# A change to a kernel

A Trainium2 kernel in raw Bass. Each change is traced through the code before it is run; then its result is given, and at the end why.

## The inputs

From the reference program:

~~~python
kernel_name = 'mk_perceiver_d1_seqx_r2_2ac3cc'
~~~

The reference program's inputs, by name, type and shape:

~~~text
x: float32 [8, 64, 512]
ctx_1024: float32 [8, 512, 512]
L0_xattn_Wq: float32 [512, 512]
L0_xattn_bq: float32 [512]
L0_xattn_Wk: float32 [512, 512]
L0_xattn_bk: float32 [512]
L0_xattn_Wv: float32 [512, 512]
L0_xattn_bv: float32 [512]
L0_xattn_Wo: float32 [512, 512]
L0_xattn_bo: float32 [512]
L0_attn_w_qkv: float32 [512, 1536]
L0_attn_proj_matrix: float32 [16, 32, 128]
L0_attn_w_out: float32 [512, 512]
L0_attn_b_out: float32 [512]
L0_ffn_gate_w: float32 [16, 512]
L0_ffn_Wg: float32 [16, 1024, 512]
L0_ffn_Wu: float32 [16, 1024, 512]
L0_ffn_Wd: float32 [16, 512, 1024]
L0_ffn_Ws_g: float32 [1024, 512]
L0_ffn_Ws_u: float32 [1024, 512]
L0_ffn_Ws_d: float32 [512, 1024]
~~~

## The kernel

This version passes the check below. Parts that the changes do not touch are left out, as marked.

~~~python
from contextlib import ExitStack
import numpy as np
import concourse.bass as bass
from concourse import mybir
F32 = mybir.dt.float32
F32R = mybir.dt.float32r
U32 = mybir.dt.uint32
ALU = mybir.AluOpType
ACT = mybir.ActivationFunctionType
AX = mybir.AxisListType
P = 128
B, L, S, D = 8, 64, 512, 512
H, HD, FEAT = 16, 32, 128
E, CAP, FF = 16, 8, 1024
TOK = B * L
NT = TOK // P
KT = D // P
NS = S // P
NF = FF // P
HPT = P // HD
PAIRS = H // 2
SLOTS = B * CAP
KVW = 48
LGW = 96
EPS = 1e-5
BANK = 512
def perceiver_block(nc, x_d, ctx_d, wq_d, bq_d, wk_d, bk_d, wv_d, bv_d, wo_d, bo_d, wqkv_d, proj_d,
                    wout_d, bout_d, gate_d, wg_d, wu_d, wd_d, wsg_d, wsu_d, wsd_d, out_d):
    main = ExitStack()
    with main:
        def sb(stack, name, shape, dt=F32):
            return stack.enter_context(nc.sbuf_tensor(name, shape, dt))
        def sem(name):
            return main.enter_context(nc.semaphore(name))
# ... lines 35 to 38 left out
        xn_T = sb(main, "xn_T", [P, KT, TOK])
# ... lines 40 to 123 left out
        def qkv_cols(part):
            if part < 4:
                return slice(0, KT), slice(D + P * part, D + P * (part + 1))
            if part < 8:
                return slice(part - 4, part - 3), slice(2 * D, 3 * D)
            return slice(0, KT), slice(P * (part - 8), P * (part - 7))
        moe = ExitStack()
        ws_g = sb(moe, "ws_g", [P, KT, FF])
# ... lines 132 to 134 left out
        ws_d = sb(moe, "ws_d", [P, NF, D])
# ... lines 136 to 147 left out
        hid = sb(moe, "hid", [P, 2, BANK])
# ... lines 149 to 158 left out
        hid_T = sb(moe, "hid_T", [P, 2, KT, P])
# ... lines 160 to 168 left out
        w_g, w_u, w_d = (w_g0, w_g1), (w_u0, w_u1), (w_d0, w_d1)
        score_T = give[:].rearrange("p b l -> p (b l)")[0:E]
        moe.close()
        ps = main.enter_context(nc.psum_tensor("ps", [P, 8, BANK], F32))
        def bank(n):
            return ps[:, n, :]
# ... lines 175 to 179 left out
        wg_in, wu_in, wd_in = ([sem(f"{n}_in{i}") for i in range(2)] for n in ("wg", "wu", "wd"))
        wsg_in, wsu_in, wsd_in = sem("wsg_in"), sem("wsu_in"), sem("wsd_in")
# ... lines 182 to 211 left out
        g_ps, u_ps, gelu_done, hid_done = sem("g_ps"), sem("u_ps"), sem("gelu_done"), sem("hid_done")
        hidT_ps, hidT_done, down_ps, half_done, eo_done = (
            sem("hidT_ps"), sem("hidT_done"), sem("down_ps"), sem("half_done"), sem("eo_done"))
        eo_sent = [sem(f"eo_sent{i}") for i in range(2)]
        sx_done = sem("sx_done")
        y_ps, y_done, out_sent = sem("y_ps"), sem("y_done"), sem("out_sent")
        PROJ, TRANS, AV = (0, 1), ((2, 3), (5, 6)), 4
        SCORE = (5, 6, 7, 2, 5, 6, 7, 3)
        GROUP = PAIRS // 2
        FIRST_K = 4
        EARLY_V = 2
        LN_BANK, RES_BANK = (2, 4, 0), (0, 4)
        ATT_BANK = (0, 1, 2, 7)
        LIN_ORDER = [("p", 8, 0), ("k", 0, 0), ("k", 0, 1), ("p", 9, 0), ("k", 0, 2), ("k", 0, 3), ("p", 10, 0), ("p", 11, 0)]
# ... lines 226 to 230 left out
        def act_relus(u):
            return u % 2 == 0 or u >= NT * KT
        for t in range(NT):
            LIN_ORDER += [("q", 2 + t // 2, 2 * t % 4), ("q", 2 + t // 2, 2 * t % 4 + 1), ("att", 0, t)]
        LIN_ORDER += [("att", 1, t) for t in range(NT)]
        QKV_BY = [("dve",)] * 4 + [("act", "dve")] * 4 + [("dve",)] * 4
        QUARTER = FF // 4
        SHARED = [("s", t, q * QUARTER, QUARTER) for t in range(NT) for q in range(4)]
        ITEMS, REST = SHARED[:2], SHARED[2:]
        for e in range(E):
            ITEMS.append(("e", e))
            for _ in range(2 if e == E - 3 else 1 if 0 < e < E - 3 else 0):
                ITEMS.append(REST.pop(0))
        AT = {item: n for n, item in enumerate(ITEMS)}
        LAST = len(ITEMS) - 1
        Y_BANK = [n for n in range(8) if n not in (2 * (LAST % 2), 2 * (LAST % 2) + 1, 4 + LAST % 2, 6 + LAST % 2)]
        def eo_rows(e):
            halves = slice(0, SLOTS), slice(SLOTS, P)
            return halves[e % 2], halves[1 - e % 2]
        def width(n):
            return ITEMS[n][3] if ITEMS[n][0] == "s" else BANK
        def shared_before(n):
            return sum(item[0] == "s" for item in ITEMS[:n])
        def qkv_bank(n):
            return n % 4 if n < 8 else n - 4
        def qkv_count(n, who):
            return sum(who in by for by in QKV_BY[:n + 1])
        block = main.enter_context(nc.Block())
        @block.sync
        def _(sp):
# ... lines 261 to 282 left out
            sp.wait_ge(qkv_lo_pool, 2 * KT)
            sp.dma_start(ws_g[:], wsg_d).then_inc(wsg_in, 16)
            sp.wait_ge(kv_ps, NT * KT)
            sp.dma_start(ws_u[:], wsu_d).then_inc(wsu_in, 16)
            sp.dma_start(w_u0[:], wu_d[0]).then_inc(wu_in[0], 16)
            sp.dma_start(w_d0[:], wd_d[0]).then_inc(wd_in[0], 16)
            sp.dma_start(ws_d[:], wsd_d).then_inc(wsd_in, 16)
            sp.wait_ge(att_done, 2 * NT)
            sp.dma_start(w_g0[:], wg_d[0]).then_inc(wg_in[0], 16)
            def expert_load(kind, e):
                tiles, src, arrived, used = {"g": (w_g, wg_d, wg_in, g_ps), "u": (w_u, wu_d, wu_in, u_ps),
                                             "d": (w_d, wd_d, wd_in, down_ps)}[kind]
                if e >= 2:
                    sp.wait_ge(used, AT["e", e - 2] + 1)
                sp.dma_start(tiles[e % 2][:], src[e]).then_inc(arrived[e % 2], 16)
            for kind in "gud":
                expert_load(kind, 1)
# ... lines 300 to 307 left out
        def _(pool):
# ... lines 309 to 311 left out
            pool.iota(iota_p[:], [[0, 1]], base=0, channel_multiplier=1,
                      allow_small_or_imprecise_dtypes=True).then_inc(consts, 1)
            pool.wait_ge(consts, 4)
            for hh in range(HPT):
# ... lines 316 to 319 left out
            def add_row_bias(i, row_bias):
                pool.wait_ge(xn_done, NT * (i + 1))
                for t in range(NT):
                    pool.tensor_tensor(x[:, t, :], x[:, t, :], row_bias[:], ALU.add).then_inc(xbias_done, 1)
            for dt in range(KT):
                pool.wait_ge(w_hi, KT + dt + 1)
# ... lines 326 to 338 left out
            for part in range(4, 12):
                tiles, cols = qkv_cols(part)
                pool.wait_ge(qkv_hi_done, part + 1)
                pool.tensor_tensor(wqkv_lo[:, tiles, cols], w_qkv[:, tiles, cols],
                                   wqkv_hi[:, tiles, cols].bitcast(F32), ALU.subtract).then_inc(qkv_lo_pool, 1)
            pool.wait_ge(rows_in, 32)
            add_row_bias(1, bout_rows)
# ... lines 346 to 351 left out
        def _(act):
            def ln_std(k, tiles=range(NT)):
                for t in tiles:
                    act.wait_ge(stats_done, NT * k + t + 1)
                    act.activation(std[:, t:t + 1], var_eps[:, t:t + 1], ACT.Sqrt).then_inc(std_done, 1)
            def ln_copy(k):
                for dt in (0, 2):
                    act.wait_ge(xnT_ps, KT * k + dt + 1)
                    act.copy(xn_T[:, dt, :], bank(LN_BANK[k] + dt)).then_inc(xnT_act, 1)
            def xn_high(k):
                for dt in range(KT):
                    act.wait_ge(xnT_ps, KT * k + dt + 1)
                    act.copy(xn_hi[:, dt, :], bank(LN_BANK[k] + dt)).then_inc(xn_hi_done, 1)
            def ctx_high(b, par):
                act.wait_ge(ctx_in, b * 16)
                act.copy(ctx_hi[:, par], ctx_raw[:]).then_inc(ctx_hi_done, 1)
            def first_high():
                for dt in range(KT):
                    act.wait_ge(wk_in[dt], 16)
                    act.copy(wk_hi[:, dt], wk_raw[:, dt]).then_inc(w_hi, 1)
                    act.wait_ge(ctx0_in[dt], 16)
                    act.copy(ctx_hi[:, 0, dt], ctx_raw[:, dt]).then_inc(ctx_hi_done, 1)
            def v_out(b, st):
                act.wait_ge(v_ps, b * NS + st + 1)
                act.copy(v_s[:, st, :], bank(PROJ[st % 2])).then_inc(v_done, 1)
            def k_out(b, ht, first=False):
                act.wait_ge(k_ps, b * KT + ht + 1)
                act.activation(k_T[:, ht, :], bank(FIRST_K + ht if first else PROJ[ht % 2]), ACT.Identity,
                               bias=bias_k[:, ht:ht + 1], scale=1.0).then_inc(k_done, 1)
            def q_out(ht):
                act.wait_ge(q_ps, ht + 1)
                act.activation(q_T[:, ht, :], bank(2 + ht), ACT.Identity,
                               bias=bias_q_scaled[:, ht:ht + 1], scale=HD ** -0.5).then_inc(q_done, 1)
            def probs_T_out(b, tiles=range(KT)):
                for ht in tiles:
                    act.wait_ge(pT_ps, b * PAIRS + 2 * ht + 1)
                    act.copy(probs_T[:, ht % 2, 0].rearrange("p s c -> p (s c)"), bank(TRANS[ht % 2][0])).then_inc(pT_done[0], 1)
            def values_and_exponents(b, early=0):
                for g in range(2):
                    for i in range(GROUP):
                        p = GROUP * g + i
                        act.wait_ge(max_done, b * PAIRS + p + 1)
                        act.activation(probs[:, p, :], bank(SCORE[p]), ACT.Exp, bias=neg_max[:, p:p + 1], scale=1.0,
                                       accum_out=row_sum[:, p:p + 1]).then_inc(exp_done, 1)
                        if i >= 2 and 2 * g + i - 2 + early < NS:
                            v_out(b, 2 * g + i - 2 + early)
# ... lines 398 to 401 left out
            for dt in range(KT):
                act.copy(wv_hi[:, dt], wv_raw[:, dt]).then_inc(w_hi, 1)
            k_out(0, 0, first=True)
            k_out(0, 1, first=True)
# ... lines 406 to 408 left out
            for dt in range(KT):
                act.copy(wq_hi[:, dt], wq_raw[:, dt]).then_inc(w_hi, 1)
            act.wait_ge(wv_split, KT)
            v_out(0, 0)
# ... lines 413 to 421 left out
            values_and_exponents(0, EARLY_V)
            def step(b, par, more=True):
                if more:
                    ctx_high(b + 1, 1 - par)
                k_out(b, 0)
                k_out(b, 1)
                k_out(b, 2)
                probs_T_out(b - 1, (0, 1))
                k_out(b, 3)
                probs_T_out(b - 1, (2, 3))
                values_and_exponents(b)
# ... lines 433 to 437 left out
            def qkv_high(parts):
                for part in parts:
                    tiles, cols = qkv_cols(part)
                    act.copy(wqkv_hi[:, tiles, cols], w_qkv[:, tiles, cols]).then_inc(qkv_hi_done, 1)
            def heads_high(n, halves, ht):
                act.wait_ge(qkv_ps, n + 1)
                for pr in range(2):
                    rows = slice(64 * pr, 64 * (pr + 1))
                    act.copy(halves[rows, ht, pr, :], ps[rows, qkv_bank(n), :]).then_inc(high_done, 1)
            ln_std(1)
            act.wait_ge(x_done, NT)
# ... lines 449 to 480 left out
            for dt in (0, 2):
                act.wait_ge(attT_ps, dt + 1)
                act.copy(att_T[:, dt, :], bank(ATT_BANK[dt])).then_inc(attT_act, 1)
            ln_std(2)
            ln_copy(2)
            act.wait_ge(lsub_done, 1)
            act.activation(logit[:], logit[:], ACT.Exp).then_inc(lexp_done, 1)
            def item_gelu(n):
                act.wait_ge(g_ps, n + 1)
                w = width(n)
                act.activation(hid[:, n % 2, 0:w], ps[:, 2 * (n % 2), 0:w], ACT.Gelu).then_inc(gelu_done, 1)
            def send(n):
                if ITEMS[n][0] == "s":
                    return
                e = ITEMS[n][1]
                act.wait_ge(eo_done, e + 1)
                for b in range(B):
                    act.dma_start(eo_slot[CAP * e:CAP * (e + 1), b, :],
                                  eo[SLOTS * (e % 2) + CAP * b:SLOTS * (e % 2) + CAP * (b + 1), :]).then_inc(eo_sent[e % 2], 16)
            def item_out(n):
                act.wait_ge(hidT_ps, n + 1)
                w = width(n)
                act.copy(hid_T[:, n % 2].rearrange("p j c -> p (j c)")[:, 0:w], ps[:, 4 + n % 2, 0:w]).then_inc(hidT_done, 1)
                if 0 < n < LAST:
                    send(n - 1)
                if n == LAST:
                    act.wait_ge(down_ps, n + 1)
                    act.copy(hid[0:64, n % 2, :], ps[0:64, 6 + n % 2, :]).then_inc(last_done[0], 1)
                elif ITEMS[n][0] == "e":
                    e = ITEMS[n][1]
                    act.wait_ge(down_ps, n + 1)
                    if e >= 2:
                        act.wait_ge(eo_sent[e % 2], 16 * B * (e // 2))
                    mine, other = eo_rows(e)
                    act.copy(eo[mine, :], ps[other, 6 + n % 2, :]).then_inc(half_done, 1)
            item_gelu(0)
            item_gelu(1)
            for g in range(2 * KT):
                half = slice(32 * (g % 2), 32 * (g % 2 + 1))
                act.wait_ge(slot_ps, g + 1)
                act.copy(x_slot[:, g // 2, :, half].rearrange("p e (t s) -> p t e s", t=2),
                         bank(5 + 2 * (g % 2)).rearrange("p (t e s) -> p t e s", t=2, e=E)).then_inc(slot_done, 1)
            item_out(0)
            for n in range(2, LAST):
                item_gelu(n)
                item_out(n - 1)
            item_out(LAST - 1)
# ... lines 528 to 531 left out
        def _(dve):
            links = [0]
            def link(ins):
                links[0] += 1
                ins.then_inc(chain, 1)
                dve.wait_ge(chain, links[0])
            def ln_stats(t):
                link(dve.bn_stats(stats[:, t, :], x[:, t, :]))
                link(dve.bn_aggr(mean_var[:, t, :], stats[:, t, :]))
                dve.tensor_scalar(var_eps[:, t:t + 1], mean_var[:, t, 1:2], EPS, None, ALU.add).then_inc(stats_done, 1)
            def ln_rows(k, t, xn):
                r, v, w = rstd[:, t:t + 1], var_eps[:, t:t + 1], newton[:, t:t + 1]
                dve.wait_ge(std_done, NT * k + t + 1)
                link(dve.reciprocal(r, std[:, t:t + 1]))
                link(dve.scalar_tensor_tensor(out=w, in0=r, scalar=r, in1=v, op0=ALU.mult, op1=ALU.mult))
                link(dve.tensor_scalar(w, w, -0.5, 1.5, ALU.mult, ALU.add))
                link(dve.tensor_tensor(r, r, w, ALU.mult))
                dve.tensor_scalar(xn[:, t, :], x[:, t, :], mean_var[:, t, 0:1], r,
                                  ALU.subtract, ALU.mult).then_inc(xn_done, 1)
            def residual_ln(k, xn):
                for t in range(NT):
                    dve.wait_ge(xbias_done, NT * (k - 1) + t + 1)
                    dve.wait_ge(res_ps, NT * (k - 1) + t + 1)
                    dve.tensor_tensor(x[:, t, :], bank(RES_BANK[k - 1] + t), x[:, t, :], ALU.add).then_inc(x_done, 1)
                    dve.wait_ge(x_done, NT * (k - 1) + t + 1)
                    ln_stats(t)
                    ln_rows(k, t, xn)
            def ln_copy(k):
                for dt in (1, 3):
                    dve.wait_ge(xnT_ps, KT * k + dt + 1)
                    dve.tensor_copy(xn_T[:, dt, :], bank(LN_BANK[k] + dt)).then_inc(xnT_dve, 1)
            def xn_low(k, lo):
                for dt in range(KT):
                    dve.wait_ge(xn_hi_done, KT * k + dt + 1)
                    dve.tensor_tensor(lo[:, dt, :], bank(LN_BANK[k] + dt), xn_hi[:, dt, :].bitcast(F32),
                                      ALU.subtract).then_inc(xn_split, 1)
            def ctx_low(b, par):
                dve.wait_ge(ctx_hi_done, b + KT)
                dve.tensor_tensor(ctx_lo[:, par], ctx_raw[:], ctx_hi[:, par].bitcast(F32),
                                  ALU.subtract).then_inc(ctx_split, 1)
            def w_low(n, lo, raw, hi):
                dve.wait_ge(w_hi, n)
                dve.tensor_tensor(lo, raw, hi.bitcast(F32), ALU.subtract).then_inc(w_split, 1)
            def first_low():
                for dt in range(KT):
                    w_low(dt + 1, wk_lo[:, dt], wk_raw[:, dt], wk_hi[:, dt])
                    dve.wait_ge(ctx_hi_done, dt + 1)
                    dve.tensor_tensor(ctx_lo[:, 0, dt], ctx_raw[:, dt], ctx_hi[:, 0, dt].bitcast(F32),
                                      ALU.subtract).then_inc(ctx_split, 1)
            def q_out(ht):
                dve.wait_ge(q_ps, ht + 1)
                dve.tensor_scalar(q_T[:, ht, :], bank(2 + ht), bias_q[:, ht:ht + 1], HD ** -0.5,
                                  ALU.add, ALU.mult).then_inc(q_done, 1)
            def probs_T_out(b, tiles=range(KT)):
                for ht in tiles:
                    dve.wait_ge(pT_ps, b * PAIRS + 2 * ht + 2)
                    dve.tensor_copy(probs_T[:, ht % 2, 1].rearrange("p s c -> p (s c)"), bank(TRANS[ht % 2][1])).then_inc(pT_done[1], 1)
            def o_out(b):
                dve.wait_ge(o_ps, b * KT + KT)
                dve.tensor_tensor(o_T[:, :, bass.ds(b * L, L)],
                                  bank(AV)[:, 0:KT * L].rearrange("p (t l) -> p t l", l=L),
                                  bias_v[:].unsqueeze(2).to_broadcast([P, KT, L]), ALU.add).then_inc(o_done, 1)
            def normalise(b, p):
                dve.wait_ge(exp_done, b * PAIRS + p + 1)
                dve.reciprocal(row_inv[:, p:p + 1], row_sum[:, p:p + 1]).then_inc(inv_done, 1)
                dve.wait_ge(inv_done, b * PAIRS + p + 1)
                dve.tensor_scalar(probs[:, p, :], probs[:, p, :], row_inv[:, p:p + 1], None,
                                  ALU.mult).then_inc(prob_done, 1)
            def softmax(b):
                for g in range(2):
                    dve.wait_ge(score_ps, 2 * b + g + 1)
                    for i in range(GROUP):
                        p = GROUP * g + i
                        dve.tensor_reduce(neg_max[:, p:p + 1], bank(SCORE[p]), AX.X, ALU.max,
                                          negate=True).then_inc(max_done, 1)
                    for i in range(GROUP):
                        normalise(b, GROUP * g + i)
# ... lines 609 to 625 left out
            def step(b, par, more=True):
                if more:
                    ctx_low(b + 1, 1 - par)
                probs_T_out(b - 1)
                o_out(b - 1)
                softmax(b)
# ... lines 632 to 638 left out
            def qkv_low(part):
                tiles, cols = qkv_cols(part)
                dve.wait_ge(qkv_hi_done, part + 1)
                dve.tensor_tensor(wqkv_lo[:, tiles, cols], w_qkv[:, tiles, cols],
                                  wqkv_hi[:, tiles, cols].bitcast(F32), ALU.subtract).then_inc(qkv_lo_dve, 1)
            highs = [0]
            def heads_low(n, halves, ht):
                for pr in range(2):
                    rows, to = slice(64 * pr, 64 * (pr + 1)), slice(64 * (1 - pr), 64 * (2 - pr))
                    highs[0] += 1
                    dve.wait_ge(high_done, highs[0])
                    ins = dve.tensor_tensor(halves[to, ht, pr, :], ps[rows, qkv_bank(n), :],
                                            halves[rows, ht, pr, :].bitcast(F32), ALU.subtract)
                ins.then_inc(qkv_dve, 1)
# ... lines 653 to 669 left out
            for kind, i, r in LIN_ORDER:
                if kind in "kq":
# ... lines 672 to 675 left out
                    if act_relus(u):
                        dve.wait_ge(frelu_done, sum(act_relus(v) for v in range(u + 1)))
                        dve.scalar_tensor_tensor(out=dst, in0=exps[:, u % 3, :], scalar=1.0,
                                                 in1=relus[:, u % 3, :], op0=ALU.min,
                                                 op1=ALU.add).then_inc(feat_done, 1)
                    else:
                        link(dve.tensor_scalar(exps[:, u % 3, :], exps[:, u % 3, :], 1.0, None, ALU.min))
                        dve.scalar_tensor_tensor(out=dst, in0=bank(u % 3), scalar=0.0, in1=exps[:, u % 3, :],
                                                 op0=ALU.max, op1=ALU.add).then_inc(feat_done, 1)
                    u += 1
                elif kind == "p":
# ... lines 687 to 716 left out
            def over_experts(v):
                return v[:].unsqueeze(2).to_broadcast([P, NT, E])
            def item_hidden(n):
                dve.wait_ge(gelu_done, n + 1)
                dve.wait_ge(u_ps, n + 1)
                w = width(n)
                dve.tensor_tensor(hid[:, n % 2, 0:w], hid[:, n % 2, 0:w], ps[:, 2 * (n % 2) + 1, 0:w],
                                  ALU.mult).then_inc(hid_done, 1)
            def item_sum(n):
                kind, i = ITEMS[n][:2]
                if kind == "s":
                    if shared_before(n):
                        dve.wait_ge(sx_done, shared_before(n))
                    dve.wait_ge(down_ps, n + 1)
                    dve.tensor_tensor(x[:, i, :], bank(6 + n % 2), x[:, i, :], ALU.add).then_inc(sx_done, 1)
                elif n == LAST:
                    dve.wait_ge(down_ps, n + 1)
                    dve.tensor_copy(hid[64:P, n % 2, :], ps[64:P, 6 + n % 2, :]).then_inc(last_done[1], 1)
                else:
                    dve.wait_ge(half_done, i + 1)
                    mine, _ = eo_rows(i)
                    dve.tensor_tensor(eo[mine, :], ps[mine, 6 + n % 2, :], eo[mine, :], ALU.add).then_inc(eo_done, 1)
            dve.wait_ge(logit_ps, 1)
            got = ps[:, 6, 0:NT * LGW].rearrange("p (t c) -> p t c", t=NT)[:, :, 0:E]
# ... lines 741 to 758 left out
            own = ident[0:E, 0:E].unsqueeze(2).to_broadcast([E, E, SLOTS])
            def spread(src, dst):
                flat = src[:].rearrange("e b c -> e (b c)").unsqueeze(1).to_broadcast([E, E, SLOTS])
                dve.tensor_tensor(dst[0:E], flat, own, ALU.mult).then_inc(spread_done, 1)
            spread(top_f, spread_i)
            pick2 = pick[:].rearrange("p e s -> p (e s)")
# ... lines 765 to 767 left out
                dve.tensor_scalar(pick2[:, cols], bank(4 + i), iota_p[:, 0:1], None, ALU.is_equal).then_inc(pick_done, 1)
            spread(top_w, spread_w)
            item_hidden(0)
            item_hidden(1)
            dve.wait_ge(pick_done, 2)
            for i in range(2):
                dve.wait_ge(pick_ps, i + 3)
# ... lines 775 to 785 left out
            for i in range(2):
                dve.wait_ge(give_ps, i + 1)
                for par in range(2):
                    src = bank(5 + 2 * i).rearrange("p (b u l) -> p b u l", u=2, l=L).rearrange(
                        "p (t v) u l -> p t v u l", v=2)[:, :, par, par, :]
                    dst = give[:, 4 * i:4 * (i + 1), :].rearrange("p (t v) l -> p t v l", v=2)[:, :, par, :]
                    dve.tensor_copy(dst, src).then_inc(give_done, 1)
            dve.wait_ge(give_ps, 3)
            dve.tensor_copy(give_last[:].rearrange("p t c -> p (t c)"), bank(4)).then_inc(give_done, 1)
            for n in range(2, LAST):
                item_hidden(n)
                item_sum(n - 1)
            item_sum(LAST - 1)
            item_hidden(LAST)
            item_sum(LAST)
            dve.wait_ge(sx_done, len(SHARED))
            for t in range(NT):
                dve.wait_ge(y_ps, t + 1)
                dve.tensor_tensor(x[:, t, :], bank(Y_BANK[t]), x[:, t, :], ALU.add).then_inc(y_done, 1)
        @block.tensor
        def _(pe):
            def ln_transpose(k, xn):
                for t in range(NT):
                    pe.wait_ge(xn_done, NT * k + t + 1)
                    for dt in range(KT):
                        ins = pe.transpose(ps[:, LN_BANK[k] + dt, P * t:P * (t + 1)], xn[:, t, P * dt:P * (dt + 1)],
                                           ident[:])
                        if t == NT - 1:
                            ins.then_inc(xnT_ps, 1)
            def product3(dst, lhs, rhs):
                (l_hi, l_lo), (r_hi, r_lo) = lhs, rhs
                for dt in range(KT):
                    for i, (a, c) in enumerate(((l_hi, r_hi), (l_hi, r_lo), (l_lo, r_hi))):
                        ins = pe.matmul(dst, a(dt), c(dt), start=(dt == 0 and i == 0), stop=(dt == KT - 1 and i == 2))
                return ins
            def first_keys():
                for dt in range(KT):
                    pe.wait_ge(w_split, dt + 1)
                    pe.wait_ge(ctx_split, dt + 1)
                    for ht in range(KT):
                        cols = slice(P * ht, P * (ht + 1))
                        for i, (w, c) in enumerate(((wk_hi, ctx_hi), (wk_hi, ctx_lo), (wk_lo, ctx_hi))):
                            ins = pe.matmul(bank(FIRST_K + ht), w[:, dt, cols], c[:, 0, dt, :],
                                            start=(dt == 0 and i == 0), stop=(dt == KT - 1 and i == 2))
                        if dt == KT - 1:
                            ins.then_inc(k_ps, 1)
            def project_k(b, par, tiles=range(KT)):
                pe.wait_ge(ctx_split, b + KT)
                for ht in tiles:
                    if ht >= 2:
                        pe.wait_ge(k_done, b * KT + ht - 1)
                    else:
                        pe.wait_ge(v_done, b * NS + ht - 1)
                    cols = slice(P * ht, P * (ht + 1))
                    product3(bank(PROJ[ht % 2]),
                             (lambda dt: wk_hi[:, dt, cols], lambda dt: wk_lo[:, dt, cols]),
                             (lambda dt: ctx_hi[:, par, dt, :], lambda dt: ctx_lo[:, par, dt, :])).then_inc(k_ps, 1)
            def project_v(b, par, st, first=False):
                if st >= 2:
                    pe.wait_ge(v_done, b * NS + st - 1)
                elif first:
                    pe.wait_ge(wv_split, KT)
                else:
                    pe.wait_ge(k_done, b * KT + st + 3)
                cols = slice(P * st, P * (st + 1))
                product3(bank(PROJ[st % 2]),
                         (lambda dt: ctx_hi[:, par, dt, cols], lambda dt: ctx_lo[:, par, dt, cols]),
                         (lambda dt: wv_hi[:, dt, :], lambda dt: wv_lo[:, dt, :])).then_inc(v_ps, 1)
            def score_group(b, g):
                for t in range(2):
                    ht = 2 * g + t
                    for j in range(HPT):
                        rows, side = slice(HD * j, HD * (j + 1)), (j + t) % 2
                        ins = pe.matmul(ps[L * side:L * (side + 1), SCORE[2 * ht + j // 2], :],
                                        q_T[rows, ht, L * b:L * (b + 1)], k_T[rows, ht, :], start=True, stop=True)
                ins.then_inc(score_ps, 1)
# ... lines 862 to 874 left out
            def probs_transpose(b, ht):
                if ht == 0:
                    pe.wait_ge(exp_done, b * PAIRS + PAIRS)
                for pr in range(2):
                    pe.wait_ge(prob_done, b * PAIRS + 2 * ht + pr + 1)
                    if ht >= 2:
                        pe.wait_ge(pT_done[pr], b * KT + ht - 1)
                    for st in range(NS):
                        ins = pe.transpose(ps[:, TRANS[ht % 2][pr], P * st:P * (st + 1)],
                                           probs[:, 2 * ht + pr, P * st:P * (st + 1)], ident[:])
                    ins.then_inc(pT_ps, 1)
            def attend(b, ht):
                for pr in range(2):
                    pe.wait_ge(pT_done[pr], b * KT + ht + 1)
                for st in range(NS):
                    for j in range(HPT):
                        pr, side = j // 2, (j + ht) % 2
                        cols = slice(P * ht + HD * j, P * ht + HD * (j + 1))
                        ins = pe.matmul(ps[HD * j:HD * (j + 1), AV, L * ht:L * (ht + 1)], v_s[:, st, cols],
                                        probs_T[:, ht % 2, pr, st, L * side:L * (side + 1)],
                                        start=(st == 0), stop=(st == NS - 1), skip_group_check=True)
                ins.then_inc(o_ps, 1)
            def attention(b):
                pe.wait_ge(v_done, b * NS + NS)
                attend(b, 0)
                attend(b, 1)
                probs_transpose(b, 2)
                probs_transpose(b, 3)
                attend(b, 2)
                attend(b, 3)
# ... lines 905 to 921 left out
            def step(b, par):
                project_k(b, par, range(KT - 1))
                probs_transpose(b - 1, 0)
                probs_transpose(b - 1, 1)
                project_k(b, par, (KT - 1,))
                attention(b - 1)
                values_and_scores(b, par)
# ... lines 929 to 933 left out
            def residual(k, rows_T, w):
                for t in range(NT):
                    for dt in range(KT):
                        ins = pe.matmul(bank(RES_BANK[k] + t), rows_T[:, dt, P * t:P * (t + 1)], w[:, dt, :],
                                        start=(dt == 0), stop=(dt == KT - 1))
                    ins.then_inc(res_ps, 1)
# ... lines 940 to 943 left out
            def qkv_out(n):
                if "act" in QKV_BY[n]:
                    pe.wait_ge(qkv_act, qkv_count(n, "act"))
                if "dve" in QKV_BY[n]:
                    pe.wait_ge(qkv_dve, qkv_count(n, "dve"))
            def qkv_project(n):
# ... lines 950 to 953 left out
                else:
                    pe.wait_ge(qkv_lo_pool, 4 if n < 8 else n - 3)
                w_part = wqkv_hi, wqkv_lo
                xn_part = xn_hi, xn_lo
# ... lines 958 to 971 left out
            for kind, i, r in LIN_ORDER:
# ... lines 973 to 1006 left out
                else:
                    for done in kv_done:
                        pe.wait_ge(done, NT * KT // 2)
                    pe.wait_ge(feat_done, 16 + 8 * (i + 1))
                    if a >= 2:
# ... lines 1012 to 1029 left out
            ln_transpose(2, xn_moe)
            pe.wait_ge(xnT_act, 2)
            pe.wait_ge(xnT_dve, 2)
            def item_up(n, weights, shared, off, in_, shared_in, done):
                dst = 2 * (n % 2) + off
                if ITEMS[n][0] == "e":
                    e = ITEMS[n][1]
                    pe.wait_ge(in_[e % 2], 16 * (e // 2 + 1))
                    for dt in range(KT):
                        for fh in range(2):
                            ins = pe.matmul(ps[64 * fh:64 * (fh + 1), dst, :], x_slot[:, dt, e, :],
                                            weights[e % 2][:, dt, BANK * fh:BANK * (fh + 1)],
                                            start=(dt == 0), stop=(dt == KT - 1), skip_group_check=True)
                else:
                    _, t, f, w = ITEMS[n]
                    pe.wait_ge(shared_in, 16)
                    for dt in range(KT):
                        ins = pe.matmul(ps[:, dst, 0:w], xn_T[:, dt, P * t:P * (t + 1)], shared[:, dt, f:f + w],
                                        start=(dt == 0), stop=(dt == KT - 1))
                ins.then_inc(done, 1)
            def item_gate(n):
                item_up(n, w_g, ws_g, 0, wg_in, wsg_in, g_ps)
            def item_value(n):
                item_up(n, w_u, ws_u, 1, wu_in, wsu_in, u_ps)
            def item_transpose(n):
                pe.wait_ge(hid_done, n + 1)
                for j in range(width(n) // P):
                    ins = pe.transpose(ps[:, 4 + n % 2, P * j:P * (j + 1)], hid[:, n % 2, P * j:P * (j + 1)], ident[:])
                ins.then_inc(hidT_ps, 1)
            def item_down(n):
                pe.wait_ge(hidT_done, n + 1)
                if ITEMS[n][0] == "e":
                    e = ITEMS[n][1]
                    pe.wait_ge(wd_in[e % 2], 16 * (e // 2 + 1))
                    for j in range(KT):
                        for fh in range(2):
                            ins = pe.matmul(ps[64 * fh:64 * (fh + 1), 6 + n % 2, :],
                                            hid_T[:, n % 2, j, 64 * fh:64 * (fh + 1)], w_d[e % 2][:, KT * fh + j, :],
                                            start=(j == 0), stop=(j == KT - 1), skip_group_check=True)
                else:
                    tiles = width(n) // P
                    pe.wait_ge(wsd_in, 16)
                    for j in range(tiles):
                        ins = pe.matmul(bank(6 + n % 2), hid_T[:, n % 2, j, :], ws_d[:, ITEMS[n][2] // P + j, :],
                                        start=(j == 0), stop=(j == tiles - 1))
                ins.then_inc(down_ps, 1)
            pe.wait_ge(gate_in, 16)
            for t in range(NT):
                for dt in range(KT):
                    ins = pe.matmul(ps[:, 6, LGW * t:LGW * (t + 1)], xn_T[:, dt, P * t:P * (t + 1)], gate[:, dt, :],
                                    start=(dt == 0), stop=(dt == KT - 1))
            ins.then_inc(logit_ps, 1)
            item_gate(0)
            pe.wait_ge(score_done, 1)
            for t in range(NT):
                ins = pe.transpose(ps[0:E, 7, P * t:P * (t + 1)], logit[:, t, :], ident[:])
            ins.then_inc(scoreT_ps, 1)
            item_value(0)
            item_gate(1)
            def to_all_rows(src, banks):
                for i in range(2):
                    pe.matmul(bank(banks[i]), ones[:], src[:].rearrange("p e s -> p (e s)")[:, BANK * i:BANK * (i + 1)],
                              start=True, stop=True).then_inc(pick_ps, 1)
            pe.wait_ge(spread_done, 1)
            to_all_rows(spread_i, (4, 5))
            item_value(1)
            pe.wait_ge(pick_done, 2)
            for g in range(2 * KT):
                if g >= 2:
# ... lines 1099 to 1103 left out
                ins.then_inc(slot_ps, 1)
            pe.wait_ge(spread_done, 2)
            to_all_rows(spread_w, (6, 4))
            pe.wait_ge(slot_done, 2 * KT)
            item_gate(2)
            pe.wait_ge(pick_done, 4)
            item_transpose(0)
            item_down(0)
            for b in range(B):
                ins = pe.transpose(ps[:, 5 + 2 * (b // 4), P * (b % 4):P * (b % 4 + 1)],
                                   pick_w[:, b].rearrange("p e c -> p (e c)"), ident[:])
                if b % 4 == 3:
                    ins.then_inc(give_ps, 1)
            pe.wait_ge(last_T_done, NT)
            for t in range(NT):
                ins = pe.transpose(ps[:, 4, P * t:P * (t + 1)], give_last_T[:, t].rearrange("p h s -> p (h s)"), ident[:])
            ins.then_inc(give_ps, 1)
            pe.wait_ge(give_done, 5)
# ... lines 1122 to 1142 left out
            for t in range(NT):
                pe.matmul(bank(Y_BANK[t]), give_last[:, t, :], hid[:, LAST % 2, :], start=False, stop=True,
                          skip_group_check=True).then_inc(y_ps, 1)
def rows_first(w, tiles):
    return np.ascontiguousarray(w.reshape(*w.shape[:-2], tiles, P, w.shape[-1]).swapaxes(-3, -2))
def kernel(**inputs):
# ... lines 1149 to 1177 left out
    args = [nc.dram_tensor(f"in_{k}", v.shape, mybir.dt.from_np(v.dtype), kind="ExternalInput").ap() for k, v in arrays.items()]
    out = nc.dram_tensor("out", (TOK, D), F32, kind="ExternalOutput").ap()
# ... lines 1180 to 1183 left out
~~~

## The check

Each version is built for the chip and then run in the instruction-level simulator with its race detector on. The run must end, and the outputs must be finite and agree with the reference within bounds. A version can fail by a data race, a semaphore race, a deadlock, NaN or inf, wrong values, a read of memory that it has not written, or a refusal by the build. The simulator fills memory that was never written with NaN and refuses most reads of bytes that still belong to an earlier tile. The race detector takes semaphore waits and drains, with what follows from them, as order. Queue order serves between TensorE's matmuls and transposes, except in the row-tile case below; on another engine it does not order a compute instruction's write after an earlier compute instruction's read, whatever the distance. It also counts as data races, when nothing orders them, two engines on one PSUM bank and 32-partition quadrant, reads included; two matmuls from different row tiles of one tiling mode into one bank and quadrant; and two Pool instructions in which different Q7 cores both read or both write the same 16 partitions, the cores being counted from each operand's start partition. A wait on an engine's compute instruction covers its earlier compute instructions. Most reads of SBUF or PSUM bytes last written under another tensor's name are refused, padding included.

## Change 1, to the kernel above

~~~diff
--- before.py
+++ after.py
@@ -234,12 +234,11 @@
             LIN_ORDER += [("q", 2 + t // 2, 2 * t % 4), ("q", 2 + t // 2, 2 * t % 4 + 1), ("att", 0, t)]
         LIN_ORDER += [("att", 1, t) for t in range(NT)]
         QKV_BY = [("dve",)] * 4 + [("act", "dve")] * 4 + [("dve",)] * 4
-        QUARTER = FF // 4
-        SHARED = [("s", t, q * QUARTER, QUARTER) for t in range(NT) for q in range(4)]
+        SHARED = [("s", i) for i in range(NF)]
         ITEMS, REST = SHARED[:2], SHARED[2:]
         for e in range(E):
             ITEMS.append(("e", e))
-            for _ in range(2 if e == E - 3 else 1 if 0 < e < E - 3 else 0):
+            if e % 2 and REST:
                 ITEMS.append(REST.pop(0))
         AT = {item: n for n, item in enumerate(ITEMS)}
         LAST = len(ITEMS) - 1
@@ -247,10 +246,16 @@
         def eo_rows(e):
             halves = slice(0, SLOTS), slice(SLOTS, P)
             return halves[e % 2], halves[1 - e % 2]
-        def width(n):
-            return ITEMS[n][3] if ITEMS[n][0] == "s" else BANK
+        def is_expert(n):
+            return ITEMS[n][0] == "e"
         def shared_before(n):
             return sum(item[0] == "s" for item in ITEMS[:n])
+        def experts_upto(n):
+            return n + 1 - shared_before(n + 1)
+        def downs_upto(n):
+            return experts_upto(n) + NT * shared_before(n + 1)
+        def shared_down_bank(n, t):
+            return (4, 6)[t % 2] + n % 2
         def qkv_bank(n):
             return n % 4 if n < 8 else n - 4
         def qkv_count(n, who):
@@ -293,7 +298,8 @@
                 tiles, src, arrived, used = {"g": (w_g, wg_d, wg_in, g_ps), "u": (w_u, wu_d, wu_in, u_ps),
                                              "d": (w_d, wd_d, wd_in, down_ps)}[kind]
                 if e >= 2:
-                    sp.wait_ge(used, AT["e", e - 2] + 1)
+                    n = AT["e", e - 2]
+                    sp.wait_ge(used, downs_upto(n) if kind == "d" else n + 1)
                 sp.dma_start(tiles[e % 2][:], src[e]).then_inc(arrived[e % 2], 16)
             for kind in "gud":
                 expert_load(kind, 1)
@@ -487,10 +493,9 @@
             act.activation(logit[:], logit[:], ACT.Exp).then_inc(lexp_done, 1)
             def item_gelu(n):
                 act.wait_ge(g_ps, n + 1)
-                w = width(n)
-                act.activation(hid[:, n % 2, 0:w], ps[:, 2 * (n % 2), 0:w], ACT.Gelu).then_inc(gelu_done, 1)
+                act.activation(hid[:, n % 2, :], bank(2 * (n % 2)), ACT.Gelu).then_inc(gelu_done, 1)
             def send(n):
-                if ITEMS[n][0] == "s":
+                if not is_expert(n):
                     return
                 e = ITEMS[n][1]
                 act.wait_ge(eo_done, e + 1)
@@ -498,28 +503,28 @@
                     act.dma_start(eo_slot[CAP * e:CAP * (e + 1), b, :],
                                   eo[SLOTS * (e % 2) + CAP * b:SLOTS * (e % 2) + CAP * (b + 1), :]).then_inc(eo_sent[e % 2], 16)
             def item_out(n):
-                act.wait_ge(hidT_ps, n + 1)
-                w = width(n)
-                act.copy(hid_T[:, n % 2].rearrange("p j c -> p (j c)")[:, 0:w], ps[:, 4 + n % 2, 0:w]).then_inc(hidT_done, 1)
+                if is_expert(n):
+                    act.wait_ge(hidT_ps, experts_upto(n))
+                    act.copy(hid_T[:, n % 2].rearrange("p j c -> p (j c)"), bank(4 + n % 2)).then_inc(hidT_done, 1)
                 if 0 < n < LAST:
                     send(n - 1)
                 if n == LAST:
-                    act.wait_ge(down_ps, n + 1)
+                    act.wait_ge(down_ps, downs_upto(n))
                     act.copy(hid[0:64, n % 2, :], ps[0:64, 6 + n % 2, :]).then_inc(last_done[0], 1)
-                elif ITEMS[n][0] == "e":
+                elif is_expert(n):
                     e = ITEMS[n][1]
-                    act.wait_ge(down_ps, n + 1)
+                    act.wait_ge(down_ps, downs_upto(n))
                     if e >= 2:
                         act.wait_ge(eo_sent[e % 2], 16 * B * (e // 2))
                     mine, other = eo_rows(e)
                     act.copy(eo[mine, :], ps[other, 6 + n % 2, :]).then_inc(half_done, 1)
             item_gelu(0)
-            item_gelu(1)
             for g in range(2 * KT):
                 half = slice(32 * (g % 2), 32 * (g % 2 + 1))
                 act.wait_ge(slot_ps, g + 1)
                 act.copy(x_slot[:, g // 2, :, half].rearrange("p e (t s) -> p t e s", t=2),
                          bank(5 + 2 * (g % 2)).rearrange("p (t e s) -> p t e s", t=2, e=E)).then_inc(slot_done, 1)
+            item_gelu(1)
             item_out(0)
             for n in range(2, LAST):
                 item_gelu(n)
@@ -719,18 +724,18 @@
             def item_hidden(n):
                 dve.wait_ge(gelu_done, n + 1)
                 dve.wait_ge(u_ps, n + 1)
-                w = width(n)
-                dve.tensor_tensor(hid[:, n % 2, 0:w], hid[:, n % 2, 0:w], ps[:, 2 * (n % 2) + 1, 0:w],
+                dve.tensor_tensor(hid[:, n % 2, :], hid[:, n % 2, :], bank(2 * (n % 2) + 1),
                                   ALU.mult).then_inc(hid_done, 1)
             def item_sum(n):
                 kind, i = ITEMS[n][:2]
                 if kind == "s":
                     if shared_before(n):
-                        dve.wait_ge(sx_done, shared_before(n))
-                    dve.wait_ge(down_ps, n + 1)
-                    dve.tensor_tensor(x[:, i, :], bank(6 + n % 2), x[:, i, :], ALU.add).then_inc(sx_done, 1)
+                        dve.wait_ge(sx_done, NT * shared_before(n))
+                    for t in range(NT):
+                        dve.wait_ge(down_ps, downs_upto(n) - NT + t + 1)
+                        dve.tensor_tensor(x[:, t, :], bank(shared_down_bank(n, t)), x[:, t, :], ALU.add).then_inc(sx_done, 1)
                 elif n == LAST:
-                    dve.wait_ge(down_ps, n + 1)
+                    dve.wait_ge(down_ps, downs_upto(n))
                     dve.tensor_copy(hid[64:P, n % 2, :], ps[64:P, 6 + n % 2, :]).then_inc(last_done[1], 1)
                 else:
                     dve.wait_ge(half_done, i + 1)
@@ -768,7 +773,6 @@
                 dve.tensor_scalar(pick2[:, cols], bank(4 + i), iota_p[:, 0:1], None, ALU.is_equal).then_inc(pick_done, 1)
             spread(top_w, spread_w)
             item_hidden(0)
-            item_hidden(1)
             dve.wait_ge(pick_done, 2)
             for i in range(2):
                 dve.wait_ge(pick_ps, i + 3)
@@ -790,6 +794,7 @@
                         "p (t v) u l -> p t v u l", v=2)[:, :, par, par, :]
                     dst = give[:, 4 * i:4 * (i + 1), :].rearrange("p (t v) l -> p t v l", v=2)[:, :, par, :]
                     dve.tensor_copy(dst, src).then_inc(give_done, 1)
+            item_hidden(1)
             dve.wait_ge(give_ps, 3)
             dve.tensor_copy(give_last[:].rearrange("p t c -> p (t c)"), bank(4)).then_inc(give_done, 1)
             for n in range(2, LAST):
@@ -798,7 +803,7 @@
             item_sum(LAST - 1)
             item_hidden(LAST)
             item_sum(LAST)
-            dve.wait_ge(sx_done, len(SHARED))
+            dve.wait_ge(sx_done, NT * len(SHARED))
             for t in range(NT):
                 dve.wait_ge(y_ps, t + 1)
                 dve.tensor_tensor(x[:, t, :], bank(Y_BANK[t]), x[:, t, :], ALU.add).then_inc(y_done, 1)
@@ -1030,9 +1035,9 @@
             ln_transpose(2, xn_moe)
             pe.wait_ge(xnT_act, 2)
             pe.wait_ge(xnT_dve, 2)
-            def item_up(n, weights, shared, off, in_, shared_in, done):
+            def item_up(n, weights, shared, off, in_, shared_in, done, steps=range(KT)):
                 dst = 2 * (n % 2) + off
-                if ITEMS[n][0] == "e":
+                if is_expert(n):
                     e = ITEMS[n][1]
                     pe.wait_ge(in_[e % 2], 16 * (e // 2 + 1))
                     for dt in range(KT):
@@ -1041,24 +1046,28 @@
                                             weights[e % 2][:, dt, BANK * fh:BANK * (fh + 1)],
                                             start=(dt == 0), stop=(dt == KT - 1), skip_group_check=True)
                 else:
-                    _, t, f, w = ITEMS[n]
+                    f = P * ITEMS[n][1]
                     pe.wait_ge(shared_in, 16)
-                    for dt in range(KT):
-                        ins = pe.matmul(ps[:, dst, 0:w], xn_T[:, dt, P * t:P * (t + 1)], shared[:, dt, f:f + w],
+                    for dt in steps:
+                        ins = pe.matmul(bank(dst), shared[:, dt, f:f + P], xn_T[:, dt, :],
                                         start=(dt == 0), stop=(dt == KT - 1))
+                    if steps[-1] < KT - 1:
+                        return
                 ins.then_inc(done, 1)
-            def item_gate(n):
-                item_up(n, w_g, ws_g, 0, wg_in, wsg_in, g_ps)
+            def item_gate(n, steps=range(KT)):
+                item_up(n, w_g, ws_g, 0, wg_in, wsg_in, g_ps, steps)
             def item_value(n):
                 item_up(n, w_u, ws_u, 1, wu_in, wsu_in, u_ps)
             def item_transpose(n):
                 pe.wait_ge(hid_done, n + 1)
-                for j in range(width(n) // P):
+                if not is_expert(n):
+                    return
+                for j in range(KT):
                     ins = pe.transpose(ps[:, 4 + n % 2, P * j:P * (j + 1)], hid[:, n % 2, P * j:P * (j + 1)], ident[:])
                 ins.then_inc(hidT_ps, 1)
             def item_down(n):
-                pe.wait_ge(hidT_done, n + 1)
-                if ITEMS[n][0] == "e":
+                if is_expert(n):
+                    pe.wait_ge(hidT_done, experts_upto(n))
                     e = ITEMS[n][1]
                     pe.wait_ge(wd_in[e % 2], 16 * (e // 2 + 1))
                     for j in range(KT):
@@ -1066,33 +1075,34 @@
                             ins = pe.matmul(ps[64 * fh:64 * (fh + 1), 6 + n % 2, :],
                                             hid_T[:, n % 2, j, 64 * fh:64 * (fh + 1)], w_d[e % 2][:, KT * fh + j, :],
                                             start=(j == 0), stop=(j == KT - 1), skip_group_check=True)
+                    ins.then_inc(down_ps, 1)
                 else:
-                    tiles = width(n) // P
                     pe.wait_ge(wsd_in, 16)
-                    for j in range(tiles):
-                        ins = pe.matmul(bank(6 + n % 2), hid_T[:, n % 2, j, :], ws_d[:, ITEMS[n][2] // P + j, :],
-                                        start=(j == 0), stop=(j == tiles - 1))
-                ins.then_inc(down_ps, 1)
+                    for t in range(NT):
+                        if t >= 2:
+                            pe.wait_ge(sx_done, NT * shared_before(n) + t - 1)
+                        pe.matmul(bank(shared_down_bank(n, t)), hid[:, n % 2, P * t:P * (t + 1)], ws_d[:, ITEMS[n][1], :],
+                                  start=True, stop=True).then_inc(down_ps, 1)
             pe.wait_ge(gate_in, 16)
             for t in range(NT):
                 for dt in range(KT):
                     ins = pe.matmul(ps[:, 6, LGW * t:LGW * (t + 1)], xn_T[:, dt, P * t:P * (t + 1)], gate[:, dt, :],
                                     start=(dt == 0), stop=(dt == KT - 1))
             ins.then_inc(logit_ps, 1)
-            item_gate(0)
+            item_gate(0, range(2))
             pe.wait_ge(score_done, 1)
             for t in range(NT):
                 ins = pe.transpose(ps[0:E, 7, P * t:P * (t + 1)], logit[:, t, :], ident[:])
             ins.then_inc(scoreT_ps, 1)
+            item_gate(0, range(2, KT))
             item_value(0)
-            item_gate(1)
             def to_all_rows(src, banks):
                 for i in range(2):
                     pe.matmul(bank(banks[i]), ones[:], src[:].rearrange("p e s -> p (e s)")[:, BANK * i:BANK * (i + 1)],
                               start=True, stop=True).then_inc(pick_ps, 1)
             pe.wait_ge(spread_done, 1)
             to_all_rows(spread_i, (4, 5))
-            item_value(1)
+            item_gate(1, range(1))
             pe.wait_ge(pick_done, 2)
             for g in range(2 * KT):
                 if g >= 2:
@@ -1104,17 +1114,20 @@
                 ins.then_inc(slot_ps, 1)
             pe.wait_ge(spread_done, 2)
             to_all_rows(spread_w, (6, 4))
+            item_gate(1, range(1, KT))
             pe.wait_ge(slot_done, 2 * KT)
             item_gate(2)
+            item_transpose(0)
             pe.wait_ge(pick_done, 4)
-            item_transpose(0)
             item_down(0)
             for b in range(B):
                 ins = pe.transpose(ps[:, 5 + 2 * (b // 4), P * (b % 4):P * (b % 4 + 1)],
                                    pick_w[:, b].rearrange("p e c -> p (e c)"), ident[:])
                 if b % 4 == 3:
                     ins.then_inc(give_ps, 1)
+            item_value(1)
             pe.wait_ge(last_T_done, NT)
+            pe.wait_ge(sx_done, NT)
             for t in range(NT):
                 ins = pe.transpose(ps[:, 4, P * t:P * (t + 1)], give_last_T[:, t].rearrange("p h s -> p (h s)"), ident[:])
             ins.then_inc(give_ps, 1)
~~~

### Trace

1. Hunks in order.
- Items: `SHARED` becomes ("s", i) for i in 0..7, interleaved after odd experts. `width` goes; `is_expert`, `experts_upto`, `downs_upto` and `shared_down_bank` come.
- SP: the "d" wait on `down_ps` becomes `downs_upto(n)`.
- ACT: `item_gelu` covers the full bank. `item_out` touches `hidT_ps`, `hid_T` and `hidT_done` only for experts. `item_gelu(1)` moves behind the slot copies.
- DVE: `item_hidden` is full width. `item_sum` does four adds per shared item from banks 4/6 + n%2. `item_hidden(1)` moves behind the give copies. The final `sx_done` total is NT*8.
- PE: `item_up` computes transposed shared products and may be split over `steps`. `item_transpose` keeps only its wait for shared items. `item_down` reads `hid` itself for shared items, with waits on `sx_done`.
- PE prologue: gates 0 and 1 are split, `item_value(1)` moves late, and `pe.wait_ge(sx_done, NT)` is added.

2. Item list. NF = 1024/128 = 8, NT = 4, KT = 4. `ITEMS` is s0, s1, e0, e1, s2, e2, e3, s3, e4, e5, s4, e6, e7, s5, e8, e9, s6, e10, e11, s7, e12, e13, e14, e15. That is 24 items, so `LAST` = 23. `LAST` was 31 and is still odd, so `Y_BANK` stays [0, 1, 4, 6]. All eight shared items are placed: two in front, then one each after e1, e3, ..., e11.

3. Shared mathematics. Gate: lhsT is `shared[:, dt, f:f + P]`, 128x128, and rhs is `xn_T[:, dt, :]`, 128x512. The output is 128 features by 512 tokens, exactly one bank of fp32. Down: lhsT is `hid[:, n % 2, P*t:P*(t+1)]` (features by tokens) and rhs is `ws_d[:, i, :]`, giving tokens by D. `wsd_in` is waited for. Both operands are SBUF and the output is PSUM. Summed over the 8 blocks, this is the full shared product.

4. Does the split of gate 0 lose its count or group? `item_gate(0, range(2))` has steps[-1] = 1 < 3 and returns without an increment. The second half runs dt 2 and 3 with start False, stop at 3, then increments. In between only bank 7 is written. Gate 1 uses range(1) and then range(1, 4) on bank 2, with banks 5, 7, 6 and 4 written between. `g_ps` is 1, then 2, then 3 from `item_gate(2)`. The groups stay intact.

5. `down_ps` counts. `downs_upto(0)` = 0 + 4 = 4, so `item_sum(0)` waits 1, 2, 3, 4. `downs_upto(2)` = 1 + 8 = 9 for e0, which matches 4 + 4 + 1. A middle item, n = 7 (s3): experts 4, shared 4, total 20, and the waits are 17..20. The last, n = 23: 16 + 32 = 48. SP's wait for e2's down weights is 9, after e0's down. Counts close.

6. Do the down banks recycle safely inside one shared item? t = 0 goes to bank 4, t = 1 to bank 6. t = 2 waits for `sx_done` >= 4*before + 1 and reuses bank 4; t = 3 waits for +2 and reuses bank 6. DVE produces these in that order, each behind its own `down_ps` wait. Closed by `pe.wait_ge(sx_done, NT * shared_before(n) + t - 1)`.

7. Across items: `item_transpose(n+2)` waits for `hid_done` >= n+3. In the DVE loop `item_hidden(n+2)` stands behind `item_sum(n)`, so that wait covers the bank reads of item n. For experts, `half_done` covers ACT's reads. Banks close.

8. Does `item_down(0)` deadlock? It needs `item_sum(0)` on DVE. That call is not among the printed lines, and the printed loop starts at `item_sum(1)`. It can only lie in left-out lines 775 to 785, before the `give_ps` waits. PE reaches `item_down(0)` before raising `give_ps`, so nothing printed forms a cycle. `item_value(1)` comes before the PE wait for `last_T_done`, and `item_hidden(1)` needs only `gelu_done` 2 and `u_ps` 2.

9. Lifetime of `hid`. Half 0 is written by `item_gelu(0)` (ACT) and `item_hidden(0)` (DVE), then read by PE. It is next written by `item_gelu(2)` on ACT. Before the change, `item_out(0)` waited for `hidT_ps` >= 1, raised by the last PE transpose reading `hid[:, 0]`, and only then did ACT go on to `item_gelu(2)`. What holds `item_gelu(2)` now?

10. The ACT sequence after the slot copies is `item_gelu(1)`, `item_out(0)`, then n = 2: `item_gelu(2)`. For n = 0, `item_out(0)` runs `if is_expert(n)` false, `0 < n` false, `n == LAST` false, `elif is_expert(n)` false. It emits nothing. `item_gelu(2)` has only `act.wait_ge(g_ps, 3)`.

11. Who raises `g_ps` to 3? `item_gate(2)`. PE order is `pe.wait_ge(slot_done, 2 * KT)`, `item_gate(2)`, `item_transpose(0)` (wait only), `pe.wait_ge(pick_done, 4)`, `item_down(0)`. The four matmuls reading `hid[:, 0, ...]` are issued after the increment that releases ACT. The increment covers only earlier PE instructions. No wait on `down_ps` or any later PE event stands before `item_gelu(2)`, so the ACT write of `hid[:, 0, :]` and the PE reads of the same bytes are unordered. For t = 2 and 3, PE even waits for DVE adds first, which lengthens the window.

12. Could a DVE path order it? ACT's waits from the slot copies on are `slot_ps` and `g_ps`, both raised by PE instructions in front of `item_down(0)`. Nor does `item_gate(2)` wait for `hid_done` 1; its printed waits are `slot_done` and `spread_done`, and the latter's `spread(top_w, spread_w)` stands before `item_hidden(0)` on DVE. So DVE's write of `hid[:, 0]` is also not ordered before `item_gelu(2)` by any printed line. The Trainium skill's overview page states that engines run in parallel and synchronise only through semaphores.

13. Remaining places. Bank 4 before `item_down(0)` is covered by `pick_done` 4. Before the give_last transposes it is covered by the new `sx_done` >= 4. Bank 0 for `item_gate(2)` was read by `item_gelu(0)`, which precedes the slot copies covered by `slot_done`. In the steady loop, PE lines are partly left out, yet `item_out` for a shared item is empty there too, so the same hazard may recur.

14. Weighing. Layout, counts and banks trace clean. The removed `hidT_ps` wait for shared items was the only printed guard on `hid` between PE's read and ACT's next Gelu. The pair `item_down(0)` / `item_gelu(2)` is unordered whatever the timing, so the detector should report it before values are compared. The forecast is a data race on `hid`.

Verdict before the run: it fails with a data race (chance of passing: 5 in 100).

### Result

The version failed with a data race.

~~~text
RaceCondition: Single-core race (core 0)
WRITE(hid) without proper synchronization with prior op READ(hid) which is PE instruction #2237, but this WRITE is only synchronized with PE instructions through #2236.
Prior Instruction I-4798 :  PE Matmult wait:S[wsd_in]>=16 out=[dt.float32@ps_set+2048:[[4096, 128], [1, 512]]] in=[dt.float32@ws_d_set:[[4096, 128], [1, 512]], dt.float32@hid_set:[[1024, 128], [1, 128]]] start_tensor_calc=True stop_tensor_calc=True tile_size=(128, 128) tile_position=(0, 0)  update:S[down_ps]++1
Current Instruction I-782 : ACT Activation wait:S[g_ps]>=3 out=[dt.float32@hid_set:[[1024, 128], [1, 512]]] in=[dt.float32@ps_set:[[4096, 128], [1, 512]], 0, 1, 0] func=ActivationFunctionType.Gelu  update:S[gelu_done]++1
~~~

## Trying a fix

Step 11 found it: ACT I-782, `item_gelu(2)` with `g_ps` >= 3, overwrites `hid` half 0, ordered only through PE #2236, while #2237, a `ws_d` matmul of `item_down(0)`, reads it. Every Gelu two items after a shared item must wait for that item's last down matmul.

~~~diff
--- before.py
+++ after.py
@@ -494,4 +494,6 @@
             def item_gelu(n):
                 act.wait_ge(g_ps, n + 1)
+                if n >= 2 and not is_expert(n - 2):
+                    act.wait_ge(down_ps, downs_upto(n - 2))
                 act.activation(hid[:, n % 2, :], bank(2 * (n % 2)), ACT.Gelu).then_inc(gelu_done, 1)
             def send(n):
~~~

For n = 2 the wait is `down_ps` >= 4, for n = 3 it is 8, each the last reader of that half; PE's earlier `hid_done` wait also orders the DVE write. The helper covers all shared items. The new risk is a cycle: `item_down(n - 2)` needs `item_sum(n - 2)`, hence `item_hidden(n - 1)` in the loop, whose Gelu precedes this wait. PE must likely issue `item_value(n - 1)` before that down, in left-out lines. A hidden second fault remains possible, but passing is likelier. Chance of passing: 84 in 100.

The patched version passed the check.

The pass confirms the missing wait and shows no deadlock. The patch cures the fault, though it was not run on a chip. It gives up the overlap of `item_down(0)` with `item_gelu(2)`. "Every Gelu two items after a shared item must wait" goes beyond the evidence: the message shows `item_gelu(2)` alone, so the waits for later items may be redundant. The order of `item_value(n - 1)` was a guess about left-out lines.

## Why change 1 failed

The deciding rule is in the check: a wait on an engine's compute instruction covers that one and its earlier compute instructions, never later ones. In the passing kernel `item_out(0)` waited for `hidT_ps` >= 1, after PE's last read of `hid` for item 0. The Trainium skill's page "Trainium Architecture — The Big Picture" calls unsynchronised concurrent access to the same memory a real hazard. On a chip ACT could overwrite `hid` before PE reads it, the more so as t = 2 and 3 wait for DVE. Not run there.

The trace in hindsight. The forecast was right, with the right cause. Steps 10 and 11 decided it.

Step 6 is false for an odd n where it names banks 4 and 6: `shared_down_bank` gives 5 and 7 there. The waits are the same, so its conclusion holds.

Step 12 is false in "its printed waits are `slot_done` and `spread_done`": item 2 is an expert, so `item_up` also waits `in_[e % 2]` >= 16, and `pick_done` >= 2 stands earlier on PE. None follows `hid_done`, so its conclusion holds. The DVE write it names is ordered in the patched version, since `down_ps` 4 lies behind `hid_done` 1.

Step 13 is false in "`item_out` for a shared item is empty there too": for `0 < n < LAST` it still calls `send(n - 1)`, which waits for `eo_done` when item n - 1 is an expert, though not for the shared item's own reads of `hid`. Its "the same hazard may recur" rested on left-out PE lines. The patched version waits after every shared item, so its pass does not tell whether the hazard recurred. Step 8 placed `item_sum(0)` in left-out lines; the pass shows no deadlock there.

To carry over. When a change makes an engine read a buffer directly instead of a copy, and makes the copy step conditional, check that the buffer's next writer is still ordered after the last new read, by a wait on that read's count or on anything that follows from it, above all in the prologue, where the released instruction may be issued before that read.
